# A change to a kernel

A Trainium2 kernel in raw Bass. Each change is traced through the code before it is run; then its result is given, and at the end why.

## The inputs

From the reference program:

~~~python
kernel_name = 'mk_flamingo_gated_d1_seqx_r8_158b79'
~~~

The reference program's inputs, by name, type and shape:

~~~text
x: float32 [4, 256, 256]
ctx_512: float32 [4, 256, 64]
g_xattn: float32 [1]
g_ffn: float32 [1]
L0_xattn_W_k: float32 [64, 64]
L0_xattn_b_k: float32 [64]
L0_xattn_ln_gamma: float32 [256]
L0_xattn_ln_beta: float32 [256]
L0_ffn_gate_weight: float32 [16, 256]
L0_ffn_e_score_correction_bias: float32 [16]
L0_ffn_gate_w: float32 [16, 128, 256]
L0_ffn_up_w: float32 [16, 128, 256]
L0_ffn_down_w: float32 [16, 256, 128]
L0_ffn_sh_gate_w: float32 [256, 256]
L0_ffn_sh_up_w: float32 [256, 256]
L0_ffn_sh_down_w: float32 [256, 256]
~~~

## The kernel

This version passes the check below.

~~~python
from contextlib import ExitStack
import concourse.bass as bass
from concourse import mybir
F32 = mybir.dt.float32
F32R = mybir.dt.float32r
ALU = mybir.AluOpType
ACT = mybir.ActivationFunctionType
AX = mybir.AxisListType
P = 128
B, S, D = 4, 256, 256
CD = 64
E, FE = 16, 128
FS = 256
GROUPS, TOPK_GROUPS, TOPK = 4, 2, 4
ROUTED_SCALE = 2.5
NT = B * S // P
HALF = 4
HTOK = HALF * P
C = D // P
NSH = FS // P
NF = NSH + E
WCOL = 2 * C * P + D
GU = 2 * C * P
SIM_SCALE = float(D) ** -0.5
LN_EPS, SIM_EPS = 1e-5, 1e-6
PEN = float(2.0 ** 127)
OUT_OF_GROUP = -PEN / 2
WEIGHTED_LAST = (NSH, NSH + 1)
BEHIND = 3
V_GAMMA, V_BETA, V_BIAS, V_GATES = 0, S, 2 * S, 2 * S + E
VROW = 2 * S + E + 2
def build(nc, x, ctxw, vecs, route_w, w_packed, out):
    x_v = x.rearrange("(t p) d -> p t d", p=P)
    out_v = out.rearrange("(t p) d -> p t d", p=P)
    w_v = w_packed.rearrange("n p c -> p n c")
    weight_rows = nc.dram_tensor("weight_rows", (2 * E, HTOK), F32, kind="Internal").ap()
    with ExitStack() as ctx:
        def sb(name, shape, dt=F32):
            return ctx.enter_context(nc.sbuf_tensor(name, shape, dt))
        def sem(name):
            return ctx.enter_context(nc.semaphore(name))
        bank = [ctx.enter_context(nc.psum_tensor(f"bank{i}", [P, 512], F32)) for i in range(8)]
        gate_ps, up_ps = bank[0:2], bank[2:4]
        acc_ps = [bank[4:6], bank[6:8]]
        kv_ps, kvT_ps = bank[4], [bank[5], bank[6], bank[5], bank[5]]
        lnT_ps = [bank[0], bank[1], bank[6], bank[7]]
        qT_ps = [bank[2], bank[3], bank[6], bank[7]]
        sim_ps = [bank[0], bank[1], bank[6], bank[7]]
        hT_ps = [bank[2], bank[3], bank[6], bank[7]]
        logitT_ps, logit_ps = [bank[4], bank[6]], [bank[5], bank[7]]
        first_row_ps = bank[6]
        ident = sb("ident", [P, P])
        before = sb("before", [P, GROUPS, GROUPS])
        zeros = sb("zeros", [P, HTOK], F32R)
        half_neg = sb("half_neg", [P, 2])
        vec = sb("vec", [P, VROW])
        gamma, beta = vec[:, V_GAMMA:V_GAMMA + S], vec[:, V_BETA:V_BETA + S]
        gamma_scaled = sb("gamma_scaled", [P, S])
        gates = sb("gates", [P, 2])
        cw = sb("cw", [CD + 1, B * S + CD])
        gw = sb("gw", [P, C, E])
        gw_parts = sb("gw_parts", [P, C, 2 * E], F32R)
        kv = sb("kv", [P, NT, CD])
        kvT = sb("kvT", [CD, B * S])
        xs = sb("xs", [P, NT, D])
        ln = sb("ln", [P, NT, D])
        lnT = sb("lnT", [P, B, C, S])
        qT = sb("qT", [CD, B, S])
        centred = sb("centred", [P, NT, S])
        logit = sb("logit", [P, NT, S])
        prob = sb("prob", [P, NT, S])
        x1 = sb("x1", [P, NT, D])
        hid = ln
        hT_hi = sb("hT_hi", [P, 2, C, HTOK], F32R)
        hT_lo = sb("hT_lo", [P, 2, C, HTOK], F32R)
        stats = sb("stats", [P, 3, NT, 6])
        meanvar = sb("meanvar", [P, 3, NT, 2])
        var_eps = sb("var_eps", [P, 3, NT])
        rstd = sb("rstd", [P, 3, NT])
        shift = sb("shift", [P, HALF])
        neg_max = sb("neg_max", [P, NT])
        exp_sum = sb("exp_sum", [P, NT])
        exp_rec = sb("exp_rec", [P, NT])
        attn_scale = sb("attn_scale", [P, NT])
        logitT = sb("logitT", [2 * E, 2, HTOK])
        route_logit = sb("route_logit", [P, 2, HALF, E])
        inv_score = sb("inv_score", [P, 2, HALF, E])
        score = sb("score", [P, NT, E])
        choice = sb("choice", [P, HALF, E])
        pairs = sb("pairs", [P, HALF * GROUPS, 6])
        gscore = sb("gscore", [P, HALF, GROUPS])
        beats = sb("beats", [P, HALF, GROUPS * GROUPS])
        ties = sb("ties", [P, HALF, GROUPS * GROUPS])
        rank = sb("rank", [P, HALF * GROUPS])
        masked = sb("masked", [P, HALF, E])
        top8 = sb("top8", [P, HALF, 8])
        replaced = sb("replaced", [P, HALF, E])
        picked = sb("picked", [P, HALF, E])
        pick_w = sb("pick_w", [P, HALF, E])
        w_sum = sb("w_sum", [P, HALF])
        w_rec = sb("w_rec", [P, HALF])
        w_tok = sb("w_tok", [P, 2, E, HALF])
        w_blk = sb("w_blk", [P, 2, E * HALF])
        w_raw = sb("w_raw", [P, NF, WCOL])
        w_hi, w_lo = sb("w_hi", [P, 2, GU], F32R), sb("w_lo", [P, 2, GU], F32R)
        wd_hi, wd_lo = sb("wd_hi", [P, BEHIND, D], F32R), sb("wd_lo", [P, BEHIND, D], F32R)
        w_row = sb("w_row", [P, 2, HTOK])
        silu_g = sb("silu_g", [P, 2, HTOK])
        weighted = sb("weighted", [P, 2, HTOK])
        act_f = sb("act_f", [P, 2, HTOK])
        act_hi, act_lo = sb("act_hi", [P, BEHIND, HTOK], F32R), sb("act_lo", [P, BEHIND, HTOK], F32R)
        x_in = [sem(f"x_in{b}") for b in range(B)]
        ctxw_in, vec_in, gw_in = sem("ctxw_in"), sem("vec_in"), sem("gw_in")
        w_in = [sem(f"w_in{i}") for i in range(2)]
        row_in = [sem(f"row_in{i}") for i in range(2)]
        rows_out = [sem(f"rows_out{c}") for c in range(2)]
        out_done = sem("out_done")
        ident_ready, consts_ready = sem("ident_ready"), sem("consts_ready")
        gates_ready, zeros_ready, warm_done = sem("gates_ready"), sem("zeros_ready"), sem("warm_done")
        kv_done, kvT_done = sem("kv_done"), sem("kvT_done")
        kv_ready, kvT_ready = sem("kv_ready"), sem("kvT_ready")
        dve_order = sem("dve_order")
        var_ready, rstd_ready = sem("var_ready"), sem("rstd_ready")
        def per_batch(name):
            return [sem(f"{name}{b}") for b in range(B)]
        ln_ready, lnT_done, lnT_ready = per_batch("ln_ready"), per_batch("lnT_done"), per_batch("lnT_ready")
        qT_done, qT_ready = per_batch("qT_done"), per_batch("qT_ready")
        sim_done, sim_read = per_batch("sim_done"), per_batch("sim_read")
        logits_ready, scale_ready, x1_ready = per_batch("logits_ready"), per_batch("scale_ready"), per_batch("x1_ready")
        max_ready, exp_ready = per_batch("max_ready"), per_batch("exp_ready")
        hid_ready, hT_done = per_batch("hid_ready"), per_batch("hT_done")
        hThi_ready, hTlo_ready = per_batch("hThi_ready"), per_batch("hTlo_ready")
        scaled_ready, gamma_ready, shift_ready = sem("scaled_ready"), sem("gamma_ready"), sem("shift_ready")
        gwhi_ready, gwlo_ready = sem("gwhi_ready"), sem("gwlo_ready")
        logitT_done, logitT_ready = sem("logitT_done"), sem("logitT_ready")
        logit_done, route_logit_ready, score_ready = sem("logit_done"), sem("route_logit_ready"), sem("score_ready")
        weights_ready, blk_ready, first_row_done = sem("weights_ready"), sem("blk_ready"), sem("first_row_done")
        hi_gu, hi_d = sem("hi_gu"), sem("hi_d")
        lo_gu, lo_d = sem("lo_gu"), sem("lo_d")
        gate_done, up_done, down_done = sem("gate_done"), sem("up_done"), sem("down_done")
        silu_done, weighted_done = sem("silu_done"), sem("weighted_done")
        act_done, acthi_done, actlo_done = sem("act_done"), sem("acthi_done"), sem("actlo_done")
        res_ready = sem("res_ready")
        block = ctx.enter_context(nc.Block())
        def tiles(b):
            return (2 * b, 2 * b + 1)
        def batch_cols(b):
            return slice(b % 2 * S, (b % 2 + 1) * S)
        def spans(first):
            return (slice(0, S), slice(S, HTOK)) if first == 2 * NF - 1 else (slice(0, HTOK),)
        def summed(b):
            return NF if b < 2 else 2 * NF - 2 + b
        def each_step(step, between):
            for k in range(2 * NF):
                step(k)
                for piece in between.get(k, ()):
                    piece()
        @block.sync
        def _(sp):
            def load_slice(n, par):
                sp.dma_start(w_raw[:, bass.ds(n, 1), :], w_v[:, bass.ds(n, 1), :]).then_inc(w_in[par], 16)
            def load_row(row, par):
                sp.dma_start(w_row[:, par, :], weight_rows[bass.ds(row, 1), :].partition_broadcast(P)
                             .rearrange("p o t -> p (o t)")).then_inc(row_in[par], 16)
            def write_rows(h):
                sp.wait_ge(blk_ready, h + 1)
                rows = weight_rows[h * E:(h + 1) * E, :].rearrange("(c n) (t q k) -> c q (n t) k", c=2, q=4, k=32)
                for c in range(2):
                    sp.dma_start(rows[c], w_blk[:, h, 32 * c:32 * c + 32]).then_inc(rows_out[c], 16)
            sp.dma_start(xs[:, 0:1, :], x_v[:, 0:1, :]).then_inc(x_in[0], 16)
            for b in range(1, B):
                sp.dma_start(xs[:, 2 * b:2 * b + 2, :], x_v[:, 2 * b:2 * b + 2, :]).then_inc(x_in[b], 16)
            ahead = 8
            for n in range(ahead):
                if n >= 2:
                    sp.wait_ge(w_in[n % 2], 16 * (n // 2))
                load_slice(n, n % 2)
            write_rows(0)
            sp.wait_ge(rows_out[0], 16)
            load_row(1, 1)
            sp.wait_ge(rows_out[1], 16)
            with sp.Fori(ahead // 2, NF // 2) as j:
                for s in range(2):
                    sp.wait_ge(w_in[s], 16 * j)
                    load_slice(2 * j + s, s)
                    sp.wait_ge(act_done, 2 * j + (s + 1 - ahead + NSH))
                    load_row(2 * j + (s + 2 - ahead), s)
            with sp.Fori(NF // 2, NF // 2 + (E - 2 - (NF - ahead)) // 2) as j:
                for s in range(2):
                    sp.wait_ge(act_done, 2 * j + (s + 1 - ahead + NSH))
                    load_row(2 * j + (s + 2 - ahead), s)
            write_rows(1)
            for c in range(2):
                sp.wait_ge(rows_out[c], 32)
            with sp.Fori(E // 2, E) as j:
                for s in range(2):
                    sp.wait_ge(act_done, 2 * j + (s - 1 + 2 * NSH))
                    load_row(2 * j + s, s)
            for t in (0, 1, 2, 3, 4, 6):
                sp.wait_ge(res_ready, t + 1)
                sp.dma_start(out_v[:, t, :], x1[:, t, :]).then_inc(out_done, 16)
            sp.wait_ge(out_done, 16 * NT)
        @block.gpsimd
        def _(pool):
            nc.gpsimd.memset(half_neg[:], -0.5).then_inc(consts_ready, 1)
            nc.gpsimd.memset(ident[:], 0.0).then_inc(ident_ready, 1)
            pool.wait_ge(ident_ready, 1)
            nc.gpsimd.affine_select(out=ident[:], in_=ident[:], compare_op=ALU.not_equal, fill=1.0,
                                    base=0, pattern=[[-1, P]], channel_multiplier=1).then_inc(ident_ready, 1)
            nc.gpsimd.memset(before[:], 0.0).then_inc(consts_ready, 1)
            pool.wait_ge(consts_ready, 2)
            for g in range(GROUPS):
                nc.gpsimd.memset(before[:, g, g:g + 1], 0.5 - TOPK_GROUPS).then_inc(consts_ready, 1)
                if g >= 1:
                    nc.gpsimd.memset(before[:, g, 0:g], 1.0).then_inc(consts_ready, 1)
            roots = [0]
            def root(layer, b):
                roots[0] += 1
                pool.wait_ge(var_ready, roots[0])
                t = slice(2 * b, 2 * b + 2)
                nc.gpsimd.tensor_tensor(rstd[:, layer, t], var_eps[:, layer, t], half_neg[:], ALU.pow)\
                  .then_inc(rstd_ready, 1)
            def low_gu(k):
                n = k % NF
                pool.wait_ge(hi_gu, k + 1)
                for c in range(0, GU, P):
                    cols = slice(c, c + P)
                    nc.gpsimd.tensor_tensor(w_lo[:, k % 2, cols], w_raw[:, n, cols], w_hi[:, k % 2, cols].bitcast(F32),
                                            ALU.subtract).then_inc(lo_gu, 1)
            def low_d(k):
                n = k % NF
                pool.wait_ge(hi_d, k + 1)
                for c in range(0, D, P):
                    cols = slice(c, c + P)
                    nc.gpsimd.tensor_tensor(wd_lo[:, k % BEHIND, cols], w_raw[:, n, GU + c:GU + c + P],
                                            wd_hi[:, k % BEHIND, cols].bitcast(F32), ALU.subtract).then_inc(lo_d, 1)
            def step(k):
                if k + 2 < 2 * NF:
                    low_gu(k + 2)
                if k + 1 < 2 * NF:
                    low_d(k + 1)
            for b in range(B):
                root(0, b)
            pool.wait_ge(gwhi_ready, 1)
            nc.gpsimd.tensor_tensor(gw_parts[:, :, E:2 * E], gw[:], gw_parts[:, :, 0:E].bitcast(F32), ALU.subtract)\
              .then_inc(gwlo_ready, 1)
            low_gu(0)
            root(1, 0)
            root(1, 1)
            pool.wait_ge(scaled_ready, 1)
            nc.gpsimd.tensor_tensor(x1[:, 3, :], prob[:, 3, :], xs[:, 3, :], ALU.add).then_inc(x1_ready[1], 1)
            root(2, 0)
            root(2, 1)
            pool.wait_ge(hid_ready[1], 2)
            low_d(0)
            low_gu(1)
            root(1, 2)
            each_step(step, {2: [lambda: root(1, 3)], 8: [lambda: root(2, 2)], 10: [lambda: root(2, 3)]})
        @block.scalar
        def _(act):
            act.dma_start(xs[:, 1:2, :], x_v[:, 1:2, :]).then_inc(x_in[0], 16)
            act.dma_start(cw[:], ctxw).then_inc(ctxw_in, 16)
            act.dma_start(vec[:], vecs.partition_broadcast(P).rearrange("p o v -> p (o v)")).then_inc(vec_in, 16)
            act.dma_start(gw[:], route_w.rearrange("(c p) e -> p c e", p=P)).then_inc(gw_in, 16)
            def high_gu(k):
                n = k % NF
                if k < NF:
                    act.wait_ge(w_in[n % 2], 16 * (n // 2 + 1))
                if k >= 2:
                    act.wait_ge(up_done, k - 1)
                nc.scalar.copy(w_hi[:, k % 2, :], w_raw[:, n, 0:GU]).then_inc(hi_gu, 1)
            def high_d(k):
                n = k % NF
                if k >= BEHIND:
                    act.wait_ge(down_done, k - BEHIND + 1)
                nc.scalar.copy(wd_hi[:, k % BEHIND, :], w_raw[:, n, GU:WCOL]).then_inc(hi_d, 1)
            def kvT_copy(b):
                act.wait_ge(kvT_done, b + 1)
                nc.scalar.copy(kvT[:, b * S:(b + 1) * S], kvT_ps[b][0:CD, batch_cols(b)]).then_inc(kvT_ready, 1)
            def kv_copy(h):
                act.wait_ge(kv_done, h + 1)
                nc.scalar.copy(kv[:, HALF * h:HALF * h + HALF, :].rearrange("p t d -> p (t d)"),
                               kv_ps[:, 0:HALF * CD]).then_inc(kv_ready, 1)
            def ln_copy(b):
                act.wait_ge(lnT_done[b], 1)
                nc.scalar.copy(lnT[:, b, :, :].rearrange("p c t -> p (c t)"), lnT_ps[b][:, :])\
                  .then_inc(lnT_ready[b], 1)
            def q_copy(b):
                act.wait_ge(qT_done[b], 1)
                nc.scalar.copy(qT[:, b, :], qT_ps[b][0:CD, 0:S]).then_inc(qT_ready[b], 1)
            def softmax_exp(b):
                act.wait_ge(max_ready[b], 1)
                for t in tiles(b):
                    nc.scalar.activation(prob[:, t, :], logit[:, t, :], ACT.Exp, bias=neg_max[:, t:t + 1],
                                         accum_out=exp_sum[:, t:t + 1]).then_inc(exp_ready[b], 1)
            def hidden_high(b):
                act.wait_ge(hT_done[b], 1)
                nc.scalar.copy(hT_hi[:, b // 2, :, b % 2 * S:(b % 2 + 1) * S],
                               hT_ps[b][:, :].rearrange("p (c t) -> p c t", c=C)).then_inc(hThi_ready[b], 1)
            def logitT_copy(h):
                act.wait_ge(logitT_done, h + 1)
                nc.scalar.copy(logitT[:, h, :], logitT_ps[h][0:2 * E, :]).then_inc(logitT_ready, 1)
            def logit_exp(h):
                act.wait_ge(route_logit_ready, h + 1)
                nc.scalar.activation(inv_score[:, h, :, :], route_logit[:, h, :, :], ACT.Exp, scale=-1.0)\
                  .then_inc(score_ready, 1)
            def step(k):
                act.wait_ge(gate_done, k + 1)
                if k >= 2:
                    act.wait_ge(act_done, k - 1)
                nc.scalar.activation(silu_g[:, k % 2, :], gate_ps[k % 2][:, :], ACT.Silu).then_inc(silu_done, 1)
                if k in table_change:
                    table_change[k]()
                if k + 2 < 2 * NF:
                    high_gu(k + 2)
                if k >= BEHIND:
                    act.wait_ge(down_done, k - BEHIND + 1)
                for s, toks in enumerate(spans(k)):
                    act.wait_ge(act_done, k + (s + 1))
                    nc.scalar.copy(act_hi[:, k % BEHIND, toks], act_f[:, k % 2, toks]).then_inc(acthi_done, 1)
                if k + 1 < 2 * NF:
                    high_d(k + 1)
            table_change = {6: lambda: (softmax_exp(2), softmax_exp(3)), 15: lambda: logit_exp(1)}
            kv_copy(0)
            kvT_copy(0)
            kvT_copy(1)
            ln_copy(0)
            act.wait_ge(vec_in, 16)
            nc.scalar.activation(gates[:], vec[:, V_GATES:V_GATES + 2], ACT.Tanh).then_inc(gates_ready, 1)
            nc.scalar.activation(gamma_scaled[:], gamma, ACT.Copy, scale=SIM_SCALE).then_inc(gamma_ready, 1)
            q_copy(0)
            act.wait_ge(gw_in, 16)
            nc.scalar.copy(gw_parts[:, :, 0:E], gw[:]).then_inc(gwhi_ready, 1)
            high_gu(0)
            ln_copy(1)
            q_copy(1)
            act.wait_ge(shift_ready, 1)
            for t in range(HALF, NT):
                nc.scalar.activation(ln[:, t, :], xs[:, t, :], ACT.Identity, scale=rstd[:, 0, t:t + 1],
                                     bias=shift[:, t - HALF:t - HALF + 1]).then_inc(ln_ready[t // 2], 1)
            kv_copy(1)
            kvT_copy(2)
            softmax_exp(0)
            ln_copy(2)
            kvT_copy(3)
            ln_copy(3)
            softmax_exp(1)
            act.wait_ge(scale_ready[1], 1)
            nc.scalar.activation(prob[:, 3, :], prob[:, 3, :], ACT.Copy, scale=attn_scale[:, 3:4])\
              .then_inc(scaled_ready, 1)
            q_copy(2)
            q_copy(3)
            high_d(0)
            high_gu(1)
            hidden_high(0)
            hidden_high(1)
            logitT_copy(0)
            logit_exp(0)
            each_step(step, {
                12: [lambda: hidden_high(2), lambda: hidden_high(3)],
                13: [lambda: logitT_copy(1)],
            })
            for t in (5, 7):
                act.wait_ge(res_ready, t + 1)
                act.dma_start(out_v[:, t, :], x1[:, t, :]).then_inc(out_done, 16)
        @block.vector
        def _(dve):
            order = [0]
            def mark(ins):
                order[0] += 1
                ins.then_inc(dve_order, 1)
                return order[0]
            def link(ins):
                dve.wait_ge(dve_order, mark(ins))
            def mean_var(layer, b, source, scale2, eps):
                marks = [mark(nc.vector.bn_stats(stats[:, layer, t, :], source(t))) for t in tiles(b)]
                for t, stats_done in zip(tiles(b), marks):
                    dve.wait_ge(dve_order, stats_done)
                    ins = nc.vector.bn_aggr(meanvar[:, layer, t, :], stats[:, layer, t, :])
                link(ins)
                ts = slice(2 * b, 2 * b + 2)
                nc.vector.tensor_scalar(var_eps[:, layer, ts], meanvar[:, layer, ts, 1], scale2, eps,
                                        ALU.mult, ALU.add).then_inc(var_ready, 1)
            def normalise(layer, b, n_root, source, dst, ready):
                dve.wait_ge(rstd_ready, n_root)
                for t in tiles(b):
                    nc.vector.tensor_scalar(dst[:, t, :], source[:, t, :], meanvar[:, layer, t, 0:1],
                                            rstd[:, layer, t:t + 1], ALU.subtract, ALU.mult).then_inc(ready[b], 1)
            def x_stats(b):
                dve.wait_ge(x_in[b], 32 if b == 0 else 16)
                mean_var(0, b, lambda t: xs[:, t, :], 1.0, LN_EPS)
            def sim_of(b, t):
                return sim_ps[b][:, (t % 2) * S:(t % 2 + 1) * S]
            def sim_stats(b):
                dve.wait_ge(sim_done[b], 1)
                mean_var(1, b, lambda t: sim_of(b, t), SIM_SCALE ** 2, SIM_EPS)
            def sim_centre(b):
                for t in tiles(b):
                    nc.vector.scalar_tensor_tensor(centred[:, t, :], sim_of(b, t), meanvar[:, 1, t, 0:1], gamma_scaled[:],
                                                   ALU.subtract, ALU.mult).then_inc(sim_read[b], 1)
            def sim_logits(b, n_root):
                dve.wait_ge(rstd_ready, n_root)
                dve.wait_ge(sim_read[b], 2)
                for t in tiles(b):
                    ins = nc.vector.scalar_tensor_tensor(logit[:, t, :], centred[:, t, :], rstd[:, 1, t:t + 1], beta,
                                                         ALU.mult, ALU.add)
                link(ins)
                ts = slice(2 * b, 2 * b + 2)
                nc.vector.tensor_reduce(neg_max[:, ts], logit[:, ts, :], AX.X, ALU.max, negate=True)\
                  .then_inc(max_ready[b], 1)
            def attention_scale(b):
                ts = slice(2 * b, 2 * b + 2)
                dve.wait_ge(exp_ready[b], 2)
                link(nc.vector.reciprocal(exp_rec[:, ts], exp_sum[:, ts]))
                nc.vector.tensor_scalar(attn_scale[:, ts], exp_rec[:, ts], gates[:, 0:1], None, ALU.mult)\
                  .then_inc(scale_ready[b], 1)
            def residual(b, ts=None):
                dve.wait_ge(scale_ready[b], 1)
                for t in ts or tiles(b):
                    nc.vector.scalar_tensor_tensor(x1[:, t, :], prob[:, t, :], attn_scale[:, t:t + 1], xs[:, t, :],
                                                   ALU.mult, ALU.add).then_inc(x1_ready[b], 1)
            def x1_stats(b):
                dve.wait_ge(x1_ready[b], 2)
                mean_var(2, b, lambda t: x1[:, t, :], 1.0, LN_EPS)
            def hidden_low(b):
                dve.wait_ge(hThi_ready[b], 1)
                cols = slice(b % 2 * S, (b % 2 + 1) * S)
                nc.vector.tensor_tensor(hT_lo[:, b // 2, :, cols], hT_ps[b][:, :].rearrange("p (c t) -> p c t", c=C),
                                        hT_hi[:, b // 2, :, cols].bitcast(F32), ALU.subtract)\
                  .then_inc(hTlo_ready[b], 1)
            def act_low(k):
                if k >= BEHIND:
                    dve.wait_ge(down_done, k - BEHIND + 1)
                for s, toks in enumerate(spans(k)):
                    dve.wait_ge(acthi_done, k + (s + 1))
                    nc.vector.tensor_tensor(act_lo[:, k % BEHIND, toks], act_f[:, k % 2, toks],
                                            act_hi[:, k % BEHIND, toks].bitcast(F32), ALU.subtract).then_inc(actlo_done, 1)
            def step(k):
                par = k % 2
                dve.wait_ge(silu_done, k + 1)
                gated = silu_g
                late = k in WEIGHTED_LAST
                if not late and k % NF >= NSH:
                    routed = k + (1 - NSH if k < NF else 1 - 2 * NSH)
                    dve.wait_ge(row_in[par], 8 * (routed - (1 - par)))
                    nc.vector.tensor_tensor(weighted[:, par, :], silu_g[:, par, :], w_row[:, par, :], ALU.mult)\
                      .then_inc(weighted_done, 1)
                    dve.wait_ge(weighted_done, routed - len(WEIGHTED_LAST))
                    gated = weighted
                dve.wait_ge(up_done, k + 1)
                if k >= 2:
                    dve.wait_ge(actlo_done, k - 1)
                for toks in spans(k):
                    ins = nc.vector.tensor_tensor(act_f[:, par, toks], up_ps[par][:, toks], gated[:, par, toks],
                                                  ALU.mult)
                    if not late:
                        ins.then_inc(act_done, 1)
                if late:
                    mul_done = mark(ins)
                if k >= 1:
                    act_low(k - 1)
                if late:
                    dve.wait_ge(dve_order, mul_done)
                    if k == NSH:
                        dve.wait_ge(first_row_done, 1)
                        row = first_row_ps[:, :]
                    else:
                        dve.wait_ge(row_in[par], 16)
                        row = w_row[:, par, :]
                    nc.vector.tensor_tensor(act_f[:, par, :], act_f[:, par, :], row, ALU.mult).then_inc(act_done, 1)
            member = choice[:].rearrange("p t (g m) -> p (t g) m", g=GROUPS)
            def add_logits(h):
                dve.wait_ge(logit_done, h + 1)
                both = logit_ps[h][:, 0:HALF * 2 * E].rearrange("p (t r e) -> p t e r", r=2, e=E)
                nc.vector.tensor_reduce(route_logit[:, h, :, :], both, AX.X, ALU.add).then_inc(route_logit_ready, 1)
            def score_groups(h):
                dve.wait_ge(score_ready, h + 1)
                bias = vec[:, V_BIAS:V_BIAS + E].unsqueeze(1).to_broadcast([P, HALF, E])
                link(nc.vector.tensor_scalar(inv_score[:, h], inv_score[:, h], 1.0, None, ALU.add))
                link(nc.vector.reciprocal(score[:, HALF * h:HALF * h + HALF, :], inv_score[:, h]))
                link(nc.vector.tensor_tensor(choice[:], score[:, HALF * h:HALF * h + HALF, :], bias, ALU.add))
                nc.vector.tensor_tensor(pairs[:, :, 0:3], member[:, :, 0:3], member[:, :, 1:4], ALU.add)
                nc.vector.tensor_tensor(pairs[:, :, 3:5], member[:, :, 0:2], member[:, :, 2:4], ALU.add)
                link(nc.vector.tensor_tensor(pairs[:, :, 5:6], member[:, :, 0:1], member[:, :, 3:4], ALU.add))
                link(nc.vector.tensor_reduce(gscore[:].rearrange("p t g -> p (t g)"), pairs[:], AX.X, ALU.max))
            def rank_groups():
                def grid(a):
                    return a.rearrange("p t (g h) -> p t g h", g=GROUPS)
                other = gscore[:].unsqueeze(2).to_broadcast([P, HALF, GROUPS, GROUPS])
                own = gscore[:].unsqueeze(3).to_broadcast([P, HALF, GROUPS, GROUPS])
                nc.vector.tensor_tensor(grid(beats[:]), other, own, ALU.is_gt)
                link(nc.vector.tensor_tensor(grid(ties[:]), other, own, ALU.is_equal))
                earlier = before[:].rearrange("p g h -> p (g h)").unsqueeze(1).to_broadcast([P, HALF, GROUPS * GROUPS])
                link(nc.vector.tensor_tensor(ties[:], ties[:], earlier, ALU.mult))
                link(nc.vector.tensor_tensor(beats[:], beats[:], ties[:], ALU.add))
                link(nc.vector.tensor_reduce(rank[:], beats[:].rearrange("p t (g h) -> p (t g) h", g=GROUPS),
                                             AX.X, ALU.add))
            def mask_groups():
                link(nc.vector.scalar_tensor_tensor(masked[:].rearrange("p t (g m) -> p (t g) m", g=GROUPS),
                                                    rank[:].unsqueeze(2).to_broadcast([P, HALF * GROUPS, E // GROUPS]),
                                                    -PEN, member, ALU.mult, ALU.min))
                for t in range(HALF):
                    ins = nc.vector.max(top8[:, t, :], masked[:, t, :])
                link(ins)
                link(nc.vector.memset(top8[:, :, TOPK:8], OUT_OF_GROUP))
                for t in range(HALF):
                    ins = nc.vector.match_replace(replaced[:, t, :], top8[:, t, :], masked[:, t, :], OUT_OF_GROUP)
                link(ins)
            def pick_experts(h):
                link(nc.vector.tensor_tensor(picked[:], masked[:], replaced[:], ALU.not_equal))
                link(nc.vector.tensor_tensor(pick_w[:], picked[:], score[:, HALF * h:HALF * h + HALF, :], ALU.mult))
                link(nc.vector.tensor_reduce(w_sum[:], pick_w[:], AX.X, ALU.add))
                link(nc.vector.tensor_scalar(w_sum[:], w_sum[:], 1.0 / ROUTED_SCALE, 1e-20 / ROUTED_SCALE,
                                             ALU.mult, ALU.add))
                link(nc.vector.reciprocal(w_rec[:], w_sum[:]))
                ins = nc.vector.tensor_tensor(w_tok[:, h, :, :].rearrange("p e t -> p t e"), pick_w[:],
                                              w_rec[:].unsqueeze(2).to_broadcast([P, HALF, E]), ALU.mult)
                ins.then_inc(weights_ready, 1)
                dve.wait_ge(weights_ready, h + 1)
                nc.vector.transpose(w_blk[:, h, :], w_tok[:, h, :, :].rearrange("p e t -> p (e t)"))\
                  .then_inc(blk_ready, 1)
            def result(b):
                dve.wait_ge(down_done, summed(b))
                for i, t in enumerate(tiles(b)):
                    nc.vector.scalar_tensor_tensor(x1[:, t, :], acc_ps[b // 2][b % 2][:, i * D:(i + 1) * D], gates[:, 1:2],
                                                   x1[:, t, :], ALU.mult, ALU.add).then_inc(res_ready, 1)
            nc.vector.memset(zeros[:].bitcast(F32), 0.0).then_inc(zeros_ready, 1)
            x_stats(0)
            normalise(0, 0, 1, xs, ln, ln_ready)
            x_stats(1)
            x_stats(2)
            normalise(0, 1, 2, xs, ln, ln_ready)
            x_stats(3)
            dve.wait_ge(gamma_ready, 1)
            sim_stats(0)
            dve.wait_ge(rstd_ready, 4)
            nc.vector.scalar_tensor_tensor(shift[:], meanvar[:, 0, HALF:NT, 0], -1.0, rstd[:, 0, HALF:NT],
                                           ALU.mult, ALU.mult).then_inc(shift_ready, 1)
            sim_centre(0)
            sim_logits(0, 5)
            sim_stats(1)
            sim_centre(1)
            sim_logits(1, 6)
            dve.wait_ge(gates_ready, 1)
            attention_scale(0)
            residual(0)
            attention_scale(1)
            x1_stats(0)
            residual(1, (2,))
            x1_stats(1)
            normalise(2, 0, 7, x1, hid, hid_ready)
            normalise(2, 1, 8, x1, hid, hid_ready)
            hidden_low(0)
            hidden_low(1)
            sim_stats(2)
            sim_centre(2)
            dve.wait_ge(consts_ready, 2 + 2 * GROUPS - 1)
            add_logits(0)
            score_groups(0)
            each_step(step, {
                0: [rank_groups],
                1: [mask_groups, lambda: pick_experts(0)],
                2: [lambda: sim_stats(3), lambda: sim_centre(3)],
                4: [lambda: sim_logits(2, 9)],
                5: [lambda: sim_logits(3, 10)],
                7: [lambda: attention_scale(2), lambda: residual(2)],
                8: [lambda: x1_stats(2)],
                9: [lambda: attention_scale(3), lambda: residual(3)],
                10: [lambda: x1_stats(3)],
                11: [lambda: normalise(2, 2, 11, x1, hid, hid_ready), lambda: normalise(2, 3, 12, x1, hid, hid_ready)],
                12: [lambda: hidden_low(2), lambda: hidden_low(3)],
                14: [lambda: add_logits(1)],
                15: [lambda: score_groups(1), rank_groups],
                16: [mask_groups],
                17: [lambda: pick_experts(1)],
                NF + 1: [lambda: result(0), lambda: result(1)],
            })
            act_low(2 * NF - 1)
            result(2)
            result(3)
        @block.tensor
        def _(pe):
            wk = cw[:, B * S:B * S + CD]
            def project(h):
                for t in range(HALF):
                    positions = slice((HALF * h + t) * P, (HALF * h + t + 1) * P)
                    last = nc.tensor.matmul(kv_ps[:, t * CD:(t + 1) * CD], cw[:, positions], wk,
                                            start=True, stop=True)
                last.then_inc(kv_done, 1)
            def project_transposed(b):
                nc.tensor.matmul(kvT_ps[b][0:CD, batch_cols(b)], wk, cw[:, b * S:(b + 1) * S], start=True, stop=True)\
                  .then_inc(kvT_done, 1)
            def transposes(b, dst, source, ready, done):
                for i, t in enumerate(tiles(b)):
                    pe.wait_ge(ready[b], i + 1)
                    for c in range(C):
                        last = nc.tensor.transpose(dst[b][:, c * S + i * P:c * S + (i + 1) * P],
                                                   source[:, t, c * P:(c + 1) * P], ident[:])
                last.then_inc(done[b], 1)
            def query(b):
                pe.wait_ge(lnT_ready[b], 1)
                pe.wait_ge(kv_ready, b // 2 + 1)
                for c in range(C):
                    last = nc.tensor.matmul(qT_ps[b][0:CD, 0:S], kv[:, 2 * b + c, :], lnT[:, b, c, :],
                                            start=(c == 0), stop=(c == C - 1))
                last.then_inc(qT_done[b], 1)
            def similarity(b):
                pe.wait_ge(qT_ready[b], 1)
                pe.wait_ge(kvT_ready, b + 1)
                for i in range(2):
                    last = nc.tensor.matmul(sim_ps[b][:, i * S:(i + 1) * S], qT[:, b, i * P:(i + 1) * P],
                                            kvT[:, b * S:(b + 1) * S], start=True, stop=True)
                last.then_inc(sim_done[b], 1)
            def hidden(b):
                pe.wait_ge(sim_read[b], 2)
                transposes(b, hT_ps, hid, hid_ready, hT_done)
            def route(h):
                for b in (2 * h, 2 * h + 1):
                    pe.wait_ge(hThi_ready[b], 1)
                pe.wait_ge(gwlo_ready, 1)
                pe.wait_ge(kv_ready, 2)
                pe.wait_ge(kvT_ready, B)
                if h == 1:
                    pe.wait_ge(hTlo_ready[2], 1)
                    pe.wait_ge(hTlo_ready[3], 1)
                moving = [(c, m) for m in (hT_hi, hT_lo) for c in range(C)]
                for i, (c, m) in enumerate(moving):
                    if i == C:
                        for b in (2 * h, 2 * h + 1):
                            pe.wait_ge(hTlo_ready[b], 1)
                    last = nc.tensor.matmul(logitT_ps[h][0:2 * E, :], gw_parts[:, c, :], m[:, h, c, :],
                                            start=(i == 0), stop=(i == len(moving) - 1))
                last.then_inc(logitT_done, 1)
            def route_back(h):
                pe.wait_ge(logitT_ready, h + 1)
                for t in range(HALF):
                    last = nc.tensor.transpose(logit_ps[h][:, t * 2 * E:(t + 1) * 2 * E],
                                               logitT[:, h, t * P:(t + 1) * P], ident[0:2 * E, 0:2 * E])
                last.then_inc(logit_done, 1)
            def first_row():
                pe.wait_ge(weights_ready, 1)
                pe.wait_ge(sim_read[2], 2)
                for t in range(HALF):
                    last = nc.tensor.transpose(first_row_ps[:, t * P:(t + 1) * P],
                                               w_tok[:, 0, 0, t:t + 1].to_broadcast([P, P]), ident[:])
                last.then_inc(first_row_done, 1)
            def product(k, dst, w0, moving, par):
                parts = [(w_hi, c, m) for c in range(C) for m in moving[c]]
                parts += [(w_lo, c, moving[c][0]) for c in range(C)]
                for i, (w, c, m) in enumerate(parts):
                    if w is w_lo:
                        pe.wait_ge(lo_gu, k * (GU // P) + (w0 // P + c + 1))
                    last = nc.tensor.matmul(dst, w[:, par, w0 + c * P:w0 + (c + 1) * P], m, start=i == 0,
                                            stop=i == len(parts) - 1, skip_group_check=True)
                return last
            def first_gate(b):
                pe.wait_ge(hi_gu, 1)
                pe.wait_ge(lo_gu, 2)
                pe.wait_ge(hThi_ready[b], 1)
                for i, (w, m) in enumerate(((w_hi, hT_hi), (w_lo, hT_hi), (w_hi, hT_lo))):
                    if m is hT_lo:
                        pe.wait_ge(hTlo_ready[b], 1)
                    for c in range(C):
                        last = nc.tensor.matmul(gate_ps[0][:, batch_cols(b)], w[:, 0, c * P:(c + 1) * P],
                                                m[:, 0, c, batch_cols(b)], start=i == c == 0,
                                                stop=i == 2 and c == C - 1, skip_group_check=True)
                return last
            def gate_up(k):
                par, half = k % 2, k // NF
                pe.wait_ge(hi_gu, k + 1)
                moving = [(hT_hi[:, half, c, :], hT_lo[:, half, c, :]) for c in range(C)]
                if k >= 2:
                    pe.wait_ge(silu_done, k - 1)
                if k == 0:
                    first_gate(1).then_inc(gate_done, 1)
                    route_back(0)
                else:
                    product(k, gate_ps[par][:, :], 0, moving, par).then_inc(gate_done, 1)
                if k >= 2:
                    pe.wait_ge(act_done, k - 1)
                product(k, up_ps[par][:, :], C * P, moving, par).then_inc(up_done, 1)
            def down(k):
                half, slot = k // NF, k % BEHIND
                if k % NF == 0:
                    pe.wait_ge(score_ready, half + 1)
                pe.wait_ge(hi_d, k + 1)
                pe.wait_ge(lo_d, (k + 1) * (D // P))
                for s, toks in enumerate(spans(k)):
                    pe.wait_ge(acthi_done, k + (s + 1))
                    for i, (w, m) in enumerate(((wd_hi, act_hi), (wd_lo, act_hi), (wd_hi, act_lo))):
                        if m is act_lo:
                            pe.wait_ge(actlo_done, k + (s + 1))
                        for t in range(toks.start // P, toks.stop // P):
                            dst = acc_ps[half][t // 2][:, t % 2 * D:(t % 2 + 1) * D]
                            last = nc.tensor.matmul(dst, m[:, slot, t * P:(t + 1) * P], w[:, slot, :],
                                                    start=k % NF == 0 and i == 0 and t % 2 == 0, stop=i == 2,
                                                    skip_group_check=True)
                    last.then_inc(down_done, 1)
            def step(k):
                gate_up(k)
                if k == NSH + 1:
                    first_row()
                if k >= 2:
                    down(k - 2)
            def keep_warm(n):
                for i in range(n):
                    last = nc.tensor.matmul(bank[5][:, :], zeros[:, 0:P], zeros[:], start=True, stop=True)
                last.then_inc(warm_done, 1)
            pe.wait_ge(zeros_ready, 1)
            keep_warm(10)
            pe.wait_ge(ctxw_in, 16)
            project(0)
            project_transposed(0)
            project_transposed(1)
            pe.wait_ge(ident_ready, 2)
            transposes(0, lnT_ps, ln, ln_ready, lnT_done)
            query(0)
            similarity(0)
            transposes(1, lnT_ps, ln, ln_ready, lnT_done)
            query(1)
            similarity(1)
            pe.wait_ge(kv_ready, 1)
            project(1)
            for b in (2, 3):
                pe.wait_ge(kvT_ready, b)
                project_transposed(b)
                transposes(b, lnT_ps, ln, ln_ready, lnT_done)
            for b in (2, 3):
                query(b)
            for b in (2, 3):
                similarity(b)
            keep_warm(2)
            hidden(0)
            hidden(1)
            first_gate(0)
            route(0)
            each_step(step, {
                12: [lambda: hidden(2), lambda: hidden(3)],
                13: [lambda: route(1)],
                14: [lambda: route_back(1)],
            })
            down(2 * NF - 2)
            down(2 * NF - 1)
def kernel(x, ctx_512, g_xattn, g_ffn, L0_xattn_W_k, L0_xattn_b_k, L0_xattn_ln_gamma, L0_xattn_ln_beta,
           L0_ffn_gate_weight, L0_ffn_e_score_correction_bias, L0_ffn_gate_w, L0_ffn_up_w, L0_ffn_down_w,
           L0_ffn_sh_gate_w, L0_ffn_sh_up_w, L0_ffn_sh_down_w):
    import numpy as np
    import concourse.bacc as bacc
    from concourse.bass_utils import run_bass_kernel_spmd as run
    def arr(a):
        return np.asarray(a)
    def slices(gate, up, down):
        n = gate.shape[0]
        parts = [w.transpose(0, 2, 1).reshape(n, C, P, P).transpose(0, 2, 1, 3).reshape(n, P, C * P)
                 for w in (gate, up)]
        return np.concatenate(parts + [down.transpose(0, 2, 1)], axis=2)
    tokens = B * S
    ctxT = arr(ctx_512).reshape(tokens, CD).T
    ones = np.ones((1, tokens), np.float32)
    wk = np.concatenate([arr(L0_xattn_W_k).T, arr(L0_xattn_b_k).reshape(1, CD)], axis=0)
    sh = slices(arr(L0_ffn_sh_gate_w).reshape(NSH, P, D), arr(L0_ffn_sh_up_w).reshape(NSH, P, D),
                arr(L0_ffn_sh_down_w).reshape(D, NSH, P).transpose(1, 0, 2))
    arrays = {
        "x_in": arr(x).reshape(tokens, D),
        "ctxw_in": np.concatenate([np.concatenate([ctxT, ones], axis=0), wk], axis=1),
        "vecs_in": np.concatenate([arr(a).reshape(-1) for a in (
            L0_xattn_ln_gamma, L0_xattn_ln_beta, L0_ffn_e_score_correction_bias, g_xattn, g_ffn)]).reshape(1, -1),
        "route_in": arr(L0_ffn_gate_weight).T,
        "w_in": np.concatenate([sh, slices(arr(L0_ffn_gate_w), arr(L0_ffn_up_w), arr(L0_ffn_down_w))], axis=0),
    }
    arrays = {k: np.ascontiguousarray(v) for k, v in arrays.items()}
    nc = bacc.Bacc("TRN2", target_bir_lowering=False, num_devices=1)
    args = [nc.dram_tensor(k, v.shape, F32, kind="ExternalInput").ap() for k, v in arrays.items()]
    out = nc.dram_tensor("out", (tokens, D), F32, kind="ExternalOutput").ap()
    build(nc, *args, out)
    r = run(nc, [arrays], core_ids=[0])
    return r.results[0]["out"].reshape(B, S, D)
~~~

## The check

Each version is built for the chip and then run in the instruction-level simulator with its race detector on. The run must end, and the outputs must be finite and agree with the reference within bounds. A version can fail by a data race, a semaphore race, a deadlock, NaN or inf, wrong values, a read of memory that it has not written, or a refusal by the build. The simulator fills memory that was never written with NaN and refuses most reads of bytes that still belong to an earlier tile. The race detector takes semaphore waits and drains, with what follows from them, as order. Queue order serves between TensorE's matmuls and transposes, except in the row-tile case below; on another engine it does not order a compute instruction's write after an earlier compute instruction's read, whatever the distance. It also counts as data races, when nothing orders them, two engines on one PSUM bank and 32-partition quadrant, reads included; two matmuls from different row tiles of one tiling mode into one bank and quadrant; and two Pool instructions in which different Q7 cores both read or both write the same 16 partitions, the cores being counted from each operand's start partition. A wait on an engine's compute instruction covers its earlier compute instructions. Most reads of SBUF or PSUM bytes last written under another tensor's name are refused, padding included.

## Change 1, to the kernel above

~~~diff
--- before.py
+++ after.py
@@ -170,6 +170,8 @@
             sp.dma_start(xs[:, 0:1, :], x_v[:, 0:1, :]).then_inc(x_in[0], 16)
             for b in range(1, B):
                 sp.dma_start(xs[:, 2 * b:2 * b + 2, :], x_v[:, 2 * b:2 * b + 2, :]).then_inc(x_in[b], 16)
+            sp.dma_start(vec[:], vecs.partition_broadcast(P).rearrange("p o v -> p (o v)")).then_inc(vec_in, 16)
+            sp.dma_start(gw[:], route_w.rearrange("(c p) e -> p c e", p=P)).then_inc(gw_in, 16)
             ahead = 8
             for n in range(ahead):
                 if n >= 2:
@@ -244,8 +246,8 @@
             pool.wait_ge(gwhi_ready, 1)
             nc.gpsimd.tensor_tensor(gw_parts[:, :, E:2 * E], gw[:], gw_parts[:, :, 0:E].bitcast(F32), ALU.subtract)\
               .then_inc(gwlo_ready, 1)
+            root(1, 0)
             low_gu(0)
-            root(1, 0)
             root(1, 1)
             pool.wait_ge(scaled_ready, 1)
             nc.gpsimd.tensor_tensor(x1[:, 3, :], prob[:, 3, :], xs[:, 3, :], ALU.add).then_inc(x1_ready[1], 1)
@@ -260,8 +262,6 @@
         def _(act):
             act.dma_start(xs[:, 1:2, :], x_v[:, 1:2, :]).then_inc(x_in[0], 16)
             act.dma_start(cw[:], ctxw).then_inc(ctxw_in, 16)
-            act.dma_start(vec[:], vecs.partition_broadcast(P).rearrange("p o v -> p (o v)")).then_inc(vec_in, 16)
-            act.dma_start(gw[:], route_w.rearrange("(c p) e -> p c e", p=P)).then_inc(gw_in, 16)
             def high_gu(k):
                 n = k % NF
                 if k < NF:
@@ -277,10 +277,11 @@
             def kvT_copy(b):
                 act.wait_ge(kvT_done, b + 1)
                 nc.scalar.copy(kvT[:, b * S:(b + 1) * S], kvT_ps[b][0:CD, batch_cols(b)]).then_inc(kvT_ready, 1)
-            def kv_copy(h):
-                act.wait_ge(kv_done, h + 1)
-                nc.scalar.copy(kv[:, HALF * h:HALF * h + HALF, :].rearrange("p t d -> p (t d)"),
-                               kv_ps[:, 0:HALF * CD]).then_inc(kv_ready, 1)
+            def kv_copy(b, batches=1):
+                act.wait_ge(kv_done, b + batches)
+                at = b % 2 * 2 * CD
+                nc.scalar.copy(kv[:, 2 * b:2 * (b + batches), :].rearrange("p t d -> p (t d)"),
+                               kv_ps[:, at:at + 2 * batches * CD]).then_inc(kv_ready, batches)
             def ln_copy(b):
                 act.wait_ge(lnT_done[b], 1)
                 nc.scalar.copy(lnT[:, b, :, :].rearrange("p c t -> p (c t)"), lnT_ps[b][:, :])\
@@ -321,35 +322,36 @@
                 if k + 1 < 2 * NF:
                     high_d(k + 1)
             table_change = {6: lambda: (softmax_exp(2), softmax_exp(3)), 15: lambda: logit_exp(1)}
+            ln_copy(0)
             kv_copy(0)
             kvT_copy(0)
-            kvT_copy(1)
-            ln_copy(0)
+            q_copy(0)
+            ln_copy(1)
             act.wait_ge(vec_in, 16)
             nc.scalar.activation(gates[:], vec[:, V_GATES:V_GATES + 2], ACT.Tanh).then_inc(gates_ready, 1)
             nc.scalar.activation(gamma_scaled[:], gamma, ACT.Copy, scale=SIM_SCALE).then_inc(gamma_ready, 1)
-            q_copy(0)
+            kv_copy(1)
+            kvT_copy(1)
+            q_copy(1)
             act.wait_ge(gw_in, 16)
             nc.scalar.copy(gw_parts[:, :, 0:E], gw[:]).then_inc(gwhi_ready, 1)
             high_gu(0)
-            ln_copy(1)
-            q_copy(1)
             act.wait_ge(shift_ready, 1)
             for t in range(HALF, NT):
                 nc.scalar.activation(ln[:, t, :], xs[:, t, :], ACT.Identity, scale=rstd[:, 0, t:t + 1],
                                      bias=shift[:, t - HALF:t - HALF + 1]).then_inc(ln_ready[t // 2], 1)
-            kv_copy(1)
+            kv_copy(2, 2)
             kvT_copy(2)
             softmax_exp(0)
             ln_copy(2)
             kvT_copy(3)
             ln_copy(3)
             softmax_exp(1)
+            q_copy(2)
+            q_copy(3)
             act.wait_ge(scale_ready[1], 1)
             nc.scalar.activation(prob[:, 3, :], prob[:, 3, :], ACT.Copy, scale=attn_scale[:, 3:4])\
               .then_inc(scaled_ready, 1)
-            q_copy(2)
-            q_copy(3)
             high_d(0)
             high_gu(1)
             hidden_high(0)
@@ -528,14 +530,14 @@
             x_stats(0)
             normalise(0, 0, 1, xs, ln, ln_ready)
             x_stats(1)
+            normalise(0, 1, 2, xs, ln, ln_ready)
             x_stats(2)
-            normalise(0, 1, 2, xs, ln, ln_ready)
             x_stats(3)
-            dve.wait_ge(gamma_ready, 1)
             sim_stats(0)
             dve.wait_ge(rstd_ready, 4)
             nc.vector.scalar_tensor_tensor(shift[:], meanvar[:, 0, HALF:NT, 0], -1.0, rstd[:, 0, HALF:NT],
                                            ALU.mult, ALU.mult).then_inc(shift_ready, 1)
+            dve.wait_ge(gamma_ready, 1)
             sim_centre(0)
             sim_logits(0, 5)
             sim_stats(1)
@@ -581,11 +583,10 @@
         @block.tensor
         def _(pe):
             wk = cw[:, B * S:B * S + CD]
-            def project(h):
-                for t in range(HALF):
-                    positions = slice((HALF * h + t) * P, (HALF * h + t + 1) * P)
-                    last = nc.tensor.matmul(kv_ps[:, t * CD:(t + 1) * CD], cw[:, positions], wk,
-                                            start=True, stop=True)
+            def project(b):
+                for t in tiles(b):
+                    at = t % HALF * CD
+                    last = nc.tensor.matmul(kv_ps[:, at:at + CD], cw[:, t * P:(t + 1) * P], wk, start=True, stop=True)
                 last.then_inc(kv_done, 1)
             def project_transposed(b):
                 nc.tensor.matmul(kvT_ps[b][0:CD, batch_cols(b)], wk, cw[:, b * S:(b + 1) * S], start=True, stop=True)\
@@ -599,7 +600,7 @@
                 last.then_inc(done[b], 1)
             def query(b):
                 pe.wait_ge(lnT_ready[b], 1)
-                pe.wait_ge(kv_ready, b // 2 + 1)
+                pe.wait_ge(kv_ready, b + 1)
                 for c in range(C):
                     last = nc.tensor.matmul(qT_ps[b][0:CD, 0:S], kv[:, 2 * b + c, :], lnT[:, b, c, :],
                                             start=(c == 0), stop=(c == C - 1))
@@ -618,7 +619,7 @@
                 for b in (2 * h, 2 * h + 1):
                     pe.wait_ge(hThi_ready[b], 1)
                 pe.wait_ge(gwlo_ready, 1)
-                pe.wait_ge(kv_ready, 2)
+                pe.wait_ge(kv_ready, B)
                 pe.wait_ge(kvT_ready, B)
                 if h == 1:
                     pe.wait_ge(hTlo_ready[2], 1)
@@ -702,35 +703,40 @@
                     first_row()
                 if k >= 2:
                     down(k - 2)
-            def keep_warm(n):
+            def keep_warm(n, idle_ps):
                 for i in range(n):
-                    last = nc.tensor.matmul(bank[5][:, :], zeros[:, 0:P], zeros[:], start=True, stop=True)
+                    last = nc.tensor.matmul(idle_ps[:, :], zeros[:, 0:P], zeros[:], start=True, stop=True)
                 last.then_inc(warm_done, 1)
             pe.wait_ge(zeros_ready, 1)
-            keep_warm(10)
+            keep_warm(10, bank[7])
+            pe.wait_ge(ident_ready, 2)
+            transposes(0, lnT_ps, ln, ln_ready, lnT_done)
             pe.wait_ge(ctxw_in, 16)
             project(0)
             project_transposed(0)
+            query(0)
+            transposes(1, lnT_ps, ln, ln_ready, lnT_done)
+            similarity(0)
+            project(1)
             project_transposed(1)
-            pe.wait_ge(ident_ready, 2)
-            transposes(0, lnT_ps, ln, ln_ready, lnT_done)
-            query(0)
-            similarity(0)
-            transposes(1, lnT_ps, ln, ln_ready, lnT_done)
             query(1)
+            keep_warm(2, bank[7])
             similarity(1)
-            pe.wait_ge(kv_ready, 1)
-            project(1)
+            pe.wait_ge(kv_ready, 2)
+            project(2)
+            project(3)
             for b in (2, 3):
                 pe.wait_ge(kvT_ready, b)
                 project_transposed(b)
                 transposes(b, lnT_ps, ln, ln_ready, lnT_done)
             for b in (2, 3):
                 query(b)
+            keep_warm(4, bank[5])
             for b in (2, 3):
                 similarity(b)
-            keep_warm(2)
+            keep_warm(5, bank[5])
             hidden(0)
+            keep_warm(1, bank[5])
             hidden(1)
             first_gate(0)
             route(0)
~~~

### Trace

1. The hunks in order.
   - SP: the `vec` and `gw` loads come onto this queue after the `xs` loads (`vec_in`, `gw_in`).
   - Pool: `root(1, 0)` goes before `low_gu(0)`.
   - ACT: the same two loads are removed. `kv_copy(b, batches=1)` copies bank 4 in pieces, and `kv_ready` rises by `batches`. The start-up order changes, and `q_copy(2)`, `q_copy(3)` precede the `scale_ready[1]` wait.
   - DVE: `normalise(0, 1, 2, ...)` precedes `x_stats(2)`. The `gamma_ready` wait moves below `shift`.
   - PE: `project(b)` is per batch; `query` waits `kv_ready` at `b + 1`; `route` waits for `B`; `keep_warm` takes a bank (7 or 5); the start-up is reordered.

2. SP loads. Who reads `vec` and `gw`? ACT waits `vec_in` 16 before Tanh and `gw_in` 16 before the `gw_parts` copy. Pool reads `gw` after `gwhi_ready`. DVE reads `beta` and the bias after `gamma_ready`, which ACT raises after `vec_in`. Each semaphore has one DMA of 16. The SP queue has no wait ahead of these loads.

3. Pool order. `roots` still counts 1-4 for layer 0, then 5 for `root(1, 0)` and 6 for `root(1, 1)`. DVE raises `var_ready` in the order x0, x1, x2, x3, sim0, sim1, so the numbers match `sim_logits(0, 5)` and `sim_logits(1, 6)`. `low_gu(0)` still waits `hi_gu` 1 and touches no `rstd` bytes.

4. `kv_copy` by hand.
   - (0): `kv_done` 1, `at` = 0, columns 0:128, `kv` tiles 0:2, `kv_ready` 1.
   - (1): `kv_done` 2, `at` = 128, columns 128:256, tiles 2:4, `kv_ready` 2.
   - (2, 2): `kv_done` 4, `at` = 0, columns 0:256, tiles 4:8, `kv_ready` 4.

   `project` writes t = 0,1 at 0,64; t = 2,3 at 128,192; t = 4,5 at 0,64; t = 6,7 at 128,192. Every copied column is the right tile, 128 elements against 128, or 256 against 256.

5. Can an ACT instruction raise a semaphore by 2? The Trainium skill's quick reference says compute semaphores step by 1, in the sentence that gives DMA 16. The printed lines show no other step for an engine instruction, so this leaves a risk of a refusal by the build. As arithmetic it is sound: `query(2)` waits 3, `query(3)` and `route` wait 4, and 4 is reached with one increment. No wait can be met early, since values 1 and 2 come from ordered ACT copies.

6. Bank 4 conflicts. Does `project(1)` write bank 4 while `kv_copy(0)` reads it? `query(0)` comes first on PE and waits `kv_ready` 1, so the copy is complete. Does `project(2)` meet `kv_copy(1)`? `pe.wait_ge(kv_ready, 2)` stands before it. `project(3)` follows with no reader, since `kv_copy(2, 2)` waits for 4. `route(0)` writes bank 4 after `kv_ready` ≥ 4. Each `start=True` clears bits, not data, so the earlier columns survive.

7. Banks 0-3.
   - `transposes(0)` writes bank 0; `ln_copy(0)` reads it; `query(0)` waits `lnT_ready[0]`, hence `similarity(0)` may overwrite.
   - `transposes(1)` is in bank 1 while ACT may read bank 2 or 5. `similarity(1)` follows `query(1)`, which waited `lnT_ready[1]`.
   - `hidden(0)` and `hidden(1)` write banks 2 and 3, after `similarity` waited `qT_ready[0]` and `qT_ready[1]`.
   - `first_gate(0)` writes bank 0 after `sim_read[0]` reached 2 in `hidden(0)`.

8. Banks 5 and 6.
   - `project_transposed(0)` fills bank 5; `similarity(0)` waits `kvT_ready` 1. `project_transposed(1)` fills bank 6 columns 256:512, and `similarity(1)` waits `kvT_ready` 2 before `transposes(2)` writes bank 6.
   - `project_transposed(2)` writes bank 5 after that wait, and (3) only after `kvT_ready` 3.

9. The new `keep_warm(4, bank[5])`: can `kvT_copy(3)` still be reading bank 5? No `kvT_ready` 4 wait precedes it. However, ACT runs `kvT_copy(3)` and then `ln_copy(3)`, and `query(3)` waits `lnT_ready[3]` before the warm matmuls. By the check's rule a wait on an engine's compute instruction covers its earlier compute instructions, so the read is complete. The later runs of 5 and 1 find no bank 5 reader, and `route_back(0)` overwrites the zeros from the same engine.

10. `keep_warm(10, bank[7])` and `keep_warm(2, bank[7])`: bank 7 is first read by `ln_copy(3)`, after `transposes(3)`. Between `query(1)` and `similarity(1)`, ACT reads banks 6 and 3 and DVE reads bank 0. No overlap. Does a set `has_written` bit spoil `transposes(3)`? Whether fp32 `transpose` begins a group is not printed. The same kind of write already landed on set bits in bank 6 columns 256:512 and in banks 2 and 3 after `query`, with correct results from the passing kernel, so the transpose must overwrite. All these matmuls start at row 0, hence no second row tile.

11. Deadlock over start-up.
   - DVE reaches `sim_stats(0)` with only Pool roots and x loads needed. PE: `transposes(0)`, project, `query(0)` needs ACT `ln_copy(0)` and `kv_copy(0)`; ACT follows exactly that order, then `kvT_copy(0)`, `q_copy(0)`.
   - `ln_copy(1)` needs `transposes(1)`, which PE issues right after `query(0)`. `similarity(0)` needs `q_copy(0)`, done. `kv_copy(1)` and `kvT_copy(1)` need projections with no wait before them. `query(1)` needs `kv_ready` 2, then `q_copy(1)`.
   - ACT then does `gwhi_ready`, freeing Pool for root 5; `shift_ready` needs `sim_done[0]` and `rstd_ready` 4. Both hold.

12. The middle stretch. `kv_copy(2, 2)` needs `project(3)`, which needs `similarity(1)`, already supplied. `kvT_copy(2)` follows `project_transposed(2)`. `softmax_exp(0)` needs root 5. `ln_copy(2)`, `kvT_copy(3)` and `ln_copy(3)` follow PE order. `softmax_exp(1)` needs root 6, behind `low_gu(0)`, supplied by `high_gu(0)`. `q_copy(2)` and `q_copy(3)` need only the queries, which need no `scaled_ready`. `attention_scale(1)` on DVE needs `exp_ready[1]`, before the moved copies.

13. DVE moves. `normalise(0, 1, 2, ...)` reads `meanvar` written before `x_stats(1)`'s `link`, and waits `rstd_ready` 2. `shift` reads `meanvar` and `rstd` of layer 0, ordered by links and `rstd_ready` 4; it does not read `gamma_scaled`. `sim_centre(0)`, the first reader of that, stands after the moved wait. Reuse of `ln` as `hid`: DVE has seen `sim_done[0]` and `sim_done[1]`, later than `transposes(0)` and `transposes(1)` on PE.

14. Weighing. Values, orders and banks all close. The riskiest new access is `keep_warm(4, bank[5])` against `kvT_copy(3)`, closed by `pe.wait_ge(lnT_ready[b], 1)` in `query(3)`. What remains is the increment of 2, a possible refusal that no printed line confirms. The forecast is that the version passes.

Verdict before the run: it passes the check (chance of passing: 87 in 100).

### Result

The version passed the check.

## Why change 1 passed

A near version failed with a data race:

~~~text
PsumBankConflict: PSUM bank conflict (core 0): Activation READ(bank4) and the earlier PE WRITE(bank4) both use PSUM bank 4, partitions 0-31, and nothing orders them: the earlier instruction is PE instruction #38 and engine Activation is only synchronized with PE instructions through #36.
Prior Instruction I-1705 :  PE Matmult out=[dt.float32@bank4_set+192:[[512, 128], [1, 64]]] in=[dt.float32@cw_set+1024:[[1088, 65], [1, 64]], dt.float32@cw_set+896:[[1088, 65], [1, 128]]] start_tensor_calc=True stop_tensor_calc=True tile_size=(128, 128) tile_position=(0, 0)  update:S[kv_done]++1
[cut]
~~~

From that version to this one:

~~~diff
--- before.py
+++ after.py
@@ -278,9 +278,9 @@
                 act.wait_ge(kvT_done, b + 1)
                 nc.scalar.copy(kvT[:, b * S:(b + 1) * S], kvT_ps[b][0:CD, batch_cols(b)]).then_inc(kvT_ready, 1)
-            def kv_copy(b):
-                act.wait_ge(kv_done, b + 1)
+            def kv_copy(b, batches=1):
+                act.wait_ge(kv_done, b + batches)
                 at = b % 2 * 2 * CD
-                nc.scalar.copy(kv[:, 2 * b:2 * b + 2, :].rearrange("p t d -> p (t d)"), kv_ps[:, at:at + 2 * CD])\
-                  .then_inc(kv_ready, 1)
+                nc.scalar.copy(kv[:, 2 * b:2 * (b + batches), :].rearrange("p t d -> p (t d)"),
+                               kv_ps[:, at:at + 2 * batches * CD]).then_inc(kv_ready, batches)
             def ln_copy(b):
                 act.wait_ge(lnT_done[b], 1)
@@ -341,6 +341,5 @@
                 nc.scalar.activation(ln[:, t, :], xs[:, t, :], ACT.Identity, scale=rstd[:, 0, t:t + 1],
                                      bias=shift[:, t - HALF:t - HALF + 1]).then_inc(ln_ready[t // 2], 1)
-            kv_copy(2)
-            kv_copy(3)
+            kv_copy(2, 2)
             kvT_copy(2)
             softmax_exp(0)
~~~

Bank 4 could most easily have broken, where PE issues `project(2)` and `project(3)` with no wait between them. In the near version `kv_copy(2)` waited for `kv_done` 3 only. It read columns 0:128 while `project(3)` could still write 128:256.

The message names PE #38 writing `bank4_set+192` from `cw_set+896`. That is t = 7 (7 × 128 = 896, 7 % 4 × 64 = 192), the last matmul of `project(3)`. Activation was synchronized only through #36, likely the end of `project(2)`. The reader is likely `kv_copy(2)`, since `pe.wait_ge(kv_ready, 2)` puts both earlier copies before these projections. Disjoint columns do not help: the check, the message and the Trainium skill's PSUM page all count bank and quadrant. The PSUM page describes a hardware error for such a pair; the near version on a chip was not run.

Here `kv_copy(2, 2)` waits with `act.wait_ge(kv_done, b + batches)`, value 4, so both projections are complete before one read of columns 0:256. Its increment of 2 takes `kv_ready` to 4, so `query(2)`, `query(3)` and `route` are served. For `kv_copy(0)` and `project(1)`, `query(0)`'s wait for `kv_ready` 1 gives the order.

The trace in hindsight. The forecast was right. Step 6 decided it: "`project(3)` follows with no reader, since `kv_copy(2, 2)` waits for 4" closes exactly the pair that the near version's message reports. Step 14 ranked `keep_warm(4, bank[5])` as the riskiest access instead; its closure in step 9, through `lnT_ready[3]`, also holds. The open doubt of step 5 is settled for this check: the build and simulator accept an ACT increment of 2, although the Trainium skill's quick reference says that compute semaphores step by 1. What a chip does with it was not run. Step 10 rested its `has_written` argument partly on the passing kernel's earlier writes, and the pass agrees with it.

To carry over. When a PSUM evacuation is split into smaller copies, check that each copy waits for every matmul that PE may issue into that bank and quadrant before the copy is complete, even where the columns are disjoint.
